# A change to a kernel

A Trainium2 kernel in raw Bass. Each change is traced through the code before it is run; then its result is given, and at the end why.

## The inputs

The reference program's inputs, by name, type and shape:

~~~text
x: float32 [8, 512, 256]
cond_256: float32 [8, 64]
L0_cond_q_right: float32 [4, 64]
L0_cond_spectral_gate: float32 [1, 1, 1, 64]
L0_ffn_W_in: float32 [256, 256]
L0_ffn_b_in: float32 [256]
L0_ffn_W_gate: float32 [256, 8]
L0_ffn_b_gate: float32 [8]
L0_ffn_W1: float32 [8, 256, 1024]
L0_ffn_b1: float32 [8, 1024]
L0_ffn_W2: float32 [8, 1024, 256]
L0_ffn_b2: float32 [8, 256]
L0_ffn_W_out: float32 [256, 256]
L0_ffn_b_out: float32 [256]
~~~

## The kernel

This version passes the check below.

~~~python
import concourse.bass as bass
from concourse import mybir
from contextlib import ExitStack
RMAX = bass.bass_isa.ReduceOp.max
def moe_program(nc, x, cond, q_right, gate, W_in, b_in, W_gate, b_gate, W1, b1, W2, b2, W_out, b_out, out):
    f32, f16, i32 = mybir.dt.float32, mybir.dt.float16, mybir.dt.int32
    ALU, ACT, AX = mybir.AluOpType, mybir.ActivationFunctionType, mybir.AxisListType
    P = 128
    N, D = x.shape
    E, _, F = W1.shape
    KD, KF = D // P, F // P
    NT = N // P
    K = 2
    TS = 256
    H = TS // P
    NTILE = (K * N + E * (TS - 1)) // TS
    NA = NTILE * H
    CH = D // 4
    NCOND = cond.shape[0]
    XG = 4
    OB = 8
    zbuf = nc.dram_tensor("z_by_token", (N, D), f32, kind="Internal").ap()
    ybuf = nc.dram_tensor("y_by_choice", (K * N + NTILE * TS, D), f32, kind="Internal").ap()
    ctx = ExitStack()
    with ctx:
        def sb(name, shape, dt):
            return ctx.enter_context(nc.sbuf_tensor(name, shape, dt))
        def sem(name):
            return ctx.enter_context(nc.semaphore(name))
        bank = [ctx.enter_context(nc.psum_tensor(f"bank{i}", [P, 512], f32)) for i in range(8)]
        FB = [bank[i] for i in (0, 1, 6, 7)]
        XB = [bank[i] for i in (2, 3)]
        YB = [bank[i] for i in (4, 5)]
        w1s = sb("w1s", [P, E, 2, KD, F], f16)
        w2s = sb("w2s", [P, E, 2, KF, D], f16)
        ident = sb("ident", [P, P], f32)
        ones = sb("ones", [P, P], f32)
        ones16 = sb("ones16", [P, P], f16)
        before = sb("before", [P, P], f16)
        mask = sb("mask", [P, CH], f32)
        iota_row = sb("iota_row", [P, P], f32)
        iota_e = sb("iota_e", [P, E], f32)
        choice_id = sb("choice_id", [P, K, NT], f32)
        pad_row = sb("pad_row", [P, NA], f32)
        scan_keep = sb("scan_keep", [P, E, NT], f32)
        qsrc = sb("qsrc", [P, 4 + NCOND + 1], f32)
        winr = sb("winr", [P, KD, D], f32)
        wgr = sb("wgr", [P, KD, E], f32)
        brow = sb("brow", [E * KF + KD, P], f32)
        bgr = sb("bgr", [1, E], f32)
        b2b = sb("b2b", [P, E, D], f32)
        boutb = sb("boutb", [P, D], f32)
        wout = sb("wout", [P, KD, D], f32)
        lq = sb("lq", [P, 4, 4], f32)
        rq = sb("rq", [P, 4, 4], f32)
        coef = sb("coef", [P, 4, 4], f32)
        ctmp = sb("ctmp", [P, 4, 4], f32)
        nrm = sb("nrm", [P, 8, 2], f32)
        qsq = sb("qsq", [P, 16], f32)
        binb = sb("binb", [P, D], f32)
        wg = sb("wg", [P, KD, E], f32)
        bT = sb("bT", [P, E * KF + KD], f32)
        bg = sb("bg", [P, E], f32)
        last1 = w1s[:, E - 1].bitcast(f32).rearrange("p l k f -> p (l k f)")
        last2 = w2s[:, E - 1].bitcast(f32).rearrange("p l k f -> p (l k f)")
        lg, pr, t3 = (last2[:, i * NT * E:(i + 1) * NT * E].rearrange("p (t e) -> p t e", t=NT) for i in range(3))
        oh = last2[:, 3 * NT * E:5 * NT * E].rearrange("p (k t e) -> p k t e", k=K, t=NT)
        tot, incl, sv = (last2[:, i * NT * E:(i + 1) * NT * E].rearrange("p (e t) -> p e t", e=E) for i in (5, 6, 7))
        ohb = w1s[:, E - 1].bitcast(f32).rearrange("p l k f -> p (l k f)").rearrange("p (s i c) -> p s i c", s=2, i=OB)
        oha = sb("oha", [P, 2, OB, NA], f32)
        rt = last1[:, 0:KD * D].rearrange("p (k d) -> p k d", k=KD)
        binrep = last1[:, 512:512 + KD * P].rearrange("p (k d) -> p k d", k=KD)
        xt_sb = last1[:, 1024:2048].rearrange("p (s t k c) -> p s t k c", s=2, t=2, k=KD)
        weff, wefft = (last2[:, i * KD * D:(i + 1) * KD * D].rearrange("p (k d) -> p k d", k=KD) for i in range(2))
        m16 = sb("m16", [P, E, NT], f16)
        mx = sb("mx", [P, 8, NT], f32)
        route = sb("route", [P, K, NT], f32)
        cnt = sb("cnt", [P, 6, E], f32)
        cnti = sb("cnti", [P, 2, E], i32)
        slot = sb("slot", [P, K, NT], f32)
        sloti = sb("sloti", [P, 3, K, NT], i32)
        slotab = sb("slotab", [P, 2, K, NT], f32)
        ptmp = sb("ptmp", [P, NA], f32)
        dst = sb("dst", [P, NA], i32)
        src = sb("src", [P, 2, NA], i32)
        tile_e = sb("tile_e", [1, NTILE], i32)
        te = sb("te", [1, 2, NTILE, E], f32)
        xss = sb("xss", [P, NT // 2], f32)
        xmax = sb("xmax", [P, 2], f32)
        wss = sb("wss", [P, E, 2], f32)
        bss = sb("bss", [P, E], f32)
        sq = sb("sq", [P, E, 2], f32)
        hw = sb("hw", [P, E, 2], i32)
        hk = sb("hk", [P, E, 2], i32)
        s12 = sb("s12", [P, E, 2], i32)
        sqo = sb("sqo", [P, 1 + E], f32)
        ho = sb("ho", [P, 1 + E], i32)
        sx = sb("sx", [P, 2], i32)
        hf = sb("hf", [P, 3, 1 + 2 * E], f32)
        kk = sb("kk", [P, 6, E], f32)
        cbits = sb("cbits", [P, 3, 2, E], i32)
        b1p = sb("b1p", [P, E, KF], f32)
        b1sq = sb("b1sq", [P, E, KF], f32)
        junk = sb("junk", [P, 2048], f16)
        zst = w1s[:, E - 2].bitcast(f32).rearrange("p l k f -> p (l k f)").rearrange("p (s c) -> p s c", s=4)
        zj = w2s[:, E - 2, 0].rearrange("p k d -> p (k d)")[:, 0:2 * D]
        RAW = KD * F
        region = sb("region", [P, 4 * RAW + 2 * XG * D], f32)
        raw1 = region[:, 0:2 * RAW].rearrange("p (s k f) -> p s k f", s=2, k=KD)
        raw2 = region[:, 2 * RAW:4 * RAW].rearrange("p (s k f) -> p s k f", s=2, k=KF)
        xin = region[:, 4 * RAW:4 * RAW + 2 * XG * D].rearrange("p (s t d) -> p s t d", s=2, t=XG)
        gx = region[:, 4 * RAW:4 * RAW + 2 * H * D].rearrange("p (s h d) -> p s h d", s=2, h=H)
        ysb = region[:, 4 * RAW + 2 * H * D:4 * RAW + 4 * H * D].rearrange("p (s h d) -> p s h d", s=2, h=H)
        midf = region[:, 0:KF * TS].rearrange("p (b c) -> p b c", b=4)
        xs = region[:, KF * TS:(KF + 2 * KD) * TS].bitcast(f16).rearrange("p (s l k t) -> p s l k t", s=2, l=2, k=KD)
        mids = region[:, (KF + 2 * KD) * TS:(3 * KF + 2 * KD) * TS].bitcast(f16).rearrange(
            "p (s l b c) -> p s l b c", s=2, l=2, b=4)
        CT = 2
        NS = NT // CT
        SL = 4
        fin = w1s[:].bitcast(f32).rearrange("p e l k f -> p (e l k f)")
        def fin_cut(at, n, pattern, **sizes):
            return fin[:, at * D:(at + n) * D].rearrange(pattern, **sizes)
        yin = fin_cut(0, SL * CT * K, "p (s t k d) -> p s t k d", s=SL, t=CT, k=K)
        xfin = fin_cut(16, SL * CT, "p (s t d) -> p s t d", s=SL, t=CT)
        xb = fin_cut(24, SL * CT, "p (s t d) -> p s t d", s=SL, t=CT)
        osb = fin_cut(32, SL * CT, "p (s t d) -> p s t d", s=SL, t=CT)
        ztok = fin_cut(40, 2 * CT, "p (s t d) -> p s t d", s=2, t=CT)
        y1r = fin_cut(44, 2 * CT, "p (s t d) -> p s t d", s=2, t=CT)
        zt = fin_cut(48, 2 * CT, "p (s t k c) -> p s t k c", s=2, t=CT, k=KD)
        s_q, s_win, s_small, s_late = sem("q_loaded"), sem("win_loaded"), sem("small_loaded"), sem("late_loaded")
        s_x = [sem(f"x_loaded{i}") for i in range(2)]
        s_w1 = [sem(f"w1_loaded{i}") for i in range(2)]
        s_w2 = [sem(f"w2_loaded{i}") for i in range(2)]
        s_const = sem("constants_ready")
        s_pc = sem("pool_chain")
        s_lr = sem("quaternion_tables_ready")
        s_dc = sem("dve_chain")
        s_ac = sem("act_chain")
        s_rep = sem("bias_replicas_ready")
        s_n2 = sem("norm_squares_ready")
        s_root = sem("norm_roots_ready")
        s_rt = sem("rotation_ready")
        s_btp = sem("biases_transposed")
        s_bt = sem("biases_copied")
        s_wep = sem("wefft_product")
        s_we = sem("wefft_copied")
        s_wgp = sem("gate_product")
        s_wg = sem("gate_copied")
        s_xtp = sem("x_transposed")
        s_xt = sem("xt_copied")
        s_zpr, s_zc, s_zsq = sem("z_and_logits_product"), sem("z_copied"), sem("z_squared")
        s_zst = [sem(f"z_stored{i}") for i in range(4)]
        s_ml = sem("logits_less_max")
        s_exp = sem("exp_ready")
        s_m = sem("choices_ready")
        s_rank = sem("ranks_product")
        s_ohe = sem("onehots_compared")
        s_oh = sem("onehots_ready")
        s_ohu = sem("onehots_used")
        s_ohp = sem("onehots_multiplied")
        s_idx = sem("slot_map_ready")
        s_xm = sem("z_norm_ready")
        s_xa = sem("z_norm_max_ready")
        s_sq1, s_sq2 = sem("w1_squared"), sem("w2_squared")
        s_sp, s_s = sem("norms_product"), sem("powers_ready")
        s_wh, s_wl = sem("weights_high"), sem("weights_low")
        s_bsq, s_bsp = sem("b1_squared"), sem("b1_norm_product")
        s_tab = sem("tables_ready")
        s_g = [sem(f"rows_gathered{i}") for i in range(2)]
        s_tp = sem("rows_transposed")
        s_xh, s_xl = sem("rows_high"), sem("rows_low")
        s_mp = sem("mid_product")
        s_mf = sem("mid_relu")
        s_mh, s_mq = sem("mid_high"), sem("mid_split")
        s_yp, s_ys = sem("y_product"), sem("y_ready")
        s_sc = [sem(f"rows_scattered{i}") for i in range(2)]
        s_yi = [sem(f"pairs_loaded{i}") for i in range(SL)]
        s_y1 = sem("first_choice_scaled")
        s_z = sem("choices_mixed")
        s_zp = sem("mix_transposed")
        s_zt = sem("mix_copied")
        s_op = sem("out_product")
        s_xb = sem("x_plus_bias")
        s_o = sem("out_ready")
        s_st = [sem(f"out_stored{i}") for i in range(SL)]
        block = ctx.enter_context(nc.Block())
        x_t = x.rearrange("(t p) d -> p t d", p=P)
        out_t = out.rearrange("(t p) d -> p t d", p=P)
        z_t = zbuf.rearrange("(t p) d -> p t d", p=P)
        y_t = ybuf[0:K * N, :].rearrange("(t p k) d -> p t k d", p=P, k=K)
        NG = NT // XG
        NB = NT * K // OB
        def quarter(e, i):
            if i < 2:
                return raw1[:, e % 2, i, :], w1s[:, e, 0, i, :], w1s[:, e, 1, i, :], s12[:, e, 0:1].bitcast(f32)
            k = slice((i - 2) * KF // 2, (i - 1) * KF // 2)
            return tuple(a.rearrange("p k d -> p (k d)") for a in (raw2[:, e % 2, k], w2s[:, e, 0, k], w2s[:, e, 1, k])
                         ) + (s12[:, e, 1:2].bitcast(f32),)
        def later(i, n):
            return not isinstance(i, int) or i >= n
        def tiles(eng, step):
            for a in range(4):
                step(a, a % 2, a // 2)
            with eng.Fori(2, NTILE // 2) as j:
                step(j * 2, 0, j)
                step(j * 2 + 1, 1, j)
            step(NTILE - 1, 0, NTILE // 2)
        def combine(eng, step):
            for i in range(SL):
                step(i, i, 0)
            with eng.Fori(1, NS // SL) as j:
                for q in range(SL):
                    step(j * SL + q, q, j)
        @block.sync
        def _(sp):
            for half in range(2):
                rows = slice(half * CH, (half + 1) * CH)
                with nc.allow_non_contiguous_dma(reason="a few hundred words, one per channel"):
                    sp.dma_start(qsrc[rows, 0:4], q_right.rearrange("c q -> q c")).then_inc(s_q, 16)
                    sp.dma_start(qsrc[rows, 4:4 + NCOND], cond.rearrange("c q -> q c")).then_inc(s_q, 16)
                    sp.dma_start(qsrc[rows, 4 + NCOND:5 + NCOND], gate.rearrange("c q -> q c")).then_inc(s_q, 16)
            sp.dma_start(winr[:], W_in.rearrange("(k p) n -> p k n", p=P)).then_inc(s_win, 16)
            sp.dma_start(binb[:], b_in.partition_broadcast(P)).then_inc(s_win, 16)
            sp.dma_start(wgr[:], W_gate.rearrange("(k p) n -> p k n", p=P)).then_inc(s_small, 16)
            sp.dma_start(brow[0:E * KF, :], b1.rearrange("e (c p) -> (e c) p", p=P)).then_inc(s_small, 16)
            sp.dma_start(brow[E * KF:E * KF + KD, :], b_in.rearrange("(k p) -> k p", p=P)).then_inc(s_small, 16)
            sp.dma_start(bgr[:], b_gate.rearrange("(a e) -> a e", a=1)).then_inc(s_small, 16)
            def load_x(g):
                if g >= 2:
                    sp.wait_ge(s_xtp, XG // 2 * (g - 1))
                sp.dma_start(xin[:, g % 2], x_t[:, g * XG:(g + 1) * XG, :]).then_inc(s_x[g % 2], 16)
            def load_w1(e):
                if e >= 2:
                    sp.wait_ge(s_wl, 4 * (e - 2) + 2)
                    sp.wait_ge(s_sq1, e - 1)
                sp.dma_start(raw1[:, e % 2], W1[e].rearrange("(k p) f -> p k f", p=P)).then_inc(s_w1[e % 2], 16)
            def load_w2(e):
                if e >= 2:
                    sp.wait_ge(s_sq2, e - 1)
                    sp.wait_ge(s_wl, 4 * (e - 1))
                sp.dma_start(raw2[:, e % 2], W2[e].rearrange("(k p) f -> p k f", p=P)).then_inc(s_w2[e % 2], 16)
            load_x(0)
            load_w1(0)
            load_w2(0)
            load_x(1)
            load_w1(1)
            load_w2(1)
            for g in range(2, NG):
                load_x(g)
                if g % 2 == 0:
                    load_w1(g // 2 + 1)
                    load_w2(g // 2 + 1)
            for e in range(NG // 2 + 1, E):
                load_w1(e)
                load_w2(e)
            sp.dma_start(wout[:], W_out.rearrange("(k p) n -> p k n", p=P)).then_inc(s_late, 16)
            sp.dma_start(b2b[:].rearrange("p e d -> p (e d)"),
                         b2.rearrange("e d -> (e d)").partition_broadcast(P)).then_inc(s_late, 16)
            sp.dma_start(boutb[:], b_out.partition_broadcast(P)).then_inc(s_late, 16)
            sp.wait_ge(s_sc[0], 16 * H * ((NTILE + 1) // 2))
            sp.wait_ge(s_sc[1], 16 * H * (NTILE // 2))
            def load(i, slot):
                if later(i, SL):
                    sp.wait_ge(s_z, i - (SL - 1))
                    sp.wait_ge(s_xb, i - (SL - 1))
                sp.dma_start(yin[:, slot], y_t[:, bass.ds(i * CT, CT)]).then_inc(s_yi[slot], 16)
                sp.dma_start(xfin[:, slot], x_t[:, bass.ds(i * CT, CT), :]).then_inc(s_yi[slot], 16)
            def store(i, slot):
                sp.wait_ge(s_o, i + 1)
                sp.dma_start(out_t[:, bass.ds(i * CT, CT), :], osb[:, slot]).then_inc(s_st[slot], 16)
            for i in range(SL):
                load(i, i)
            with sp.Fori(0, NS // SL - 1) as j:
                for q in range(SL):
                    load(j * SL + (q + SL), q)
                    store(j * SL + q, q)
            for i in range(NS - SL, NS):
                store(i, i % SL)
            for slot in range(SL):
                sp.wait_ge(s_st[slot], 16 * (NS // SL))
        @block.gpsimd
        def _(pool):
            chain = [0]
            def link(ins):
                chain[0] += 1
                ins.then_inc(s_pc, 1)
                pool.wait_ge(s_pc, chain[0])
            g = nc.gpsimd
            link(g.memset(ident[:], 0.0))
            g.affine_select(out=ident[:], in_=ident[:], compare_op=ALU.not_equal, fill=1.0, base=0,
                            pattern=[[-1, P]], channel_multiplier=1)
            link(g.memset(mask[:], 0.0))
            link(g.affine_select(out=mask[:], in_=mask[:], compare_op=ALU.not_equal, fill=1.0, base=0,
                                 pattern=[[-1, CH]], channel_multiplier=1))
            link(g.affine_select(out=mask[:], in_=mask[:], compare_op=ALU.not_equal, fill=1.0, base=-CH,
                                 pattern=[[-1, CH]], channel_multiplier=1))
            link(g.memset(before[:], 0.0))
            link(g.affine_select(out=before[:], in_=before[:], compare_op=ALU.is_ge, fill=1.0, base=0,
                                 pattern=[[-1, P]], channel_multiplier=1))
            g.memset(ones[:], 1.0)
            g.memset(ones16[:], 1.0)
            g.iota(iota_row[:], [[1, P]], base=0, channel_multiplier=0, allow_small_or_imprecise_dtypes=True)
            g.iota(iota_e[:], [[1, E]], base=-E, channel_multiplier=0, allow_small_or_imprecise_dtypes=True)
            g.iota(choice_id[:], [[1, K], [K * P, NT]], base=1, channel_multiplier=K,
                   allow_small_or_imprecise_dtypes=True)
            g.iota(pad_row[:], [[P, NA]], base=K * N + 1, channel_multiplier=1,
                   allow_small_or_imprecise_dtypes=True)
            link(g.memset(scan_keep[:], 1.0))
            g.memset(scan_keep[:, :, 0:1], 0.0).then_inc(s_const, 1)
            pool.wait_ge(s_q, 16 * 6)
            LQ = [[0, -1, -2, -3], [1, 0, -3, 2], [2, 3, 0, -1], [3, -2, 1, 0]]
            RQ = [[0, 1, 2, 3], [-1, 0, -3, 2], [-2, 3, 0, -1], [-3, -2, 1, 0]]
            for table, first, signs in ((lq, 4, LQ), (rq, 0, RQ)):
                for i in range(4):
                    for j in range(4):
                        q = signs[i][j]
                        last = g.tensor_scalar(table[:, i, j:j + 1], qsrc[:, first + abs(q):first + abs(q) + 1],
                                               -1.0 if q < 0 else 1.0, None, ALU.mult)
            last.then_inc(s_lr, 1)
            for i in range(NT // 2):
                pool.wait_ge(s_zc, i + 1)
                pool.dma_start(z_t[:, 2 * i:2 * i + 2, :], zst[:, i % 4].rearrange("p (t d) -> p t d", t=2)
                               ).then_inc(s_zst[i % 4], 16)
            pool.wait_ge(s_xm, 1)
            g.partition_all_reduce(xmax[:, 1:2], xmax[:, 0:1], P, RMAX).then_inc(s_xa, 1)
            for b in range(NB):
                pool.wait_ge(s_ohe, b + 1)
                k, t = divmod(b * OB, NT)
                g.tensor_tensor(oha[:, b % 2], oha[:, b % 2],
                                choice_id[:, k, t:t + OB].unsqueeze(2).to_broadcast([P, OB, NA]),
                                ALU.mult).then_inc(s_oh, 1)
            def gather(a):
                for h in range(H):
                    at = src[:, 1, a * H + h:a * H + h + 1]
                    g.indirect_dma_start(out=gx[:, a % 2, h, :], out_offset=None, in_=zbuf,
                                         in_offset=bass.IndirectOffsetOnAxis(ap=at, axis=0)).then_inc(s_g[a % 2], 16)
            def scatter(a):
                pool.wait_ge(s_ys, a + 1)
                for h in range(H):
                    at = dst[:, a * H + h:a * H + h + 1]
                    g.indirect_dma_start(out=ybuf, out_offset=bass.IndirectOffsetOnAxis(ap=at, axis=0),
                                         in_=ysb[:, a % 2, h, :], in_offset=None).then_inc(s_sc[a % 2], 16)
            pool.wait_ge(s_idx, 1)
            for q in range(4):
                pool.wait_ge(s_zst[q], 16 * (NT // 8))
            gather(0)
            gather(1)
            for a in range(NTILE):
                if a + 2 < NTILE:
                    pool.wait_ge(s_tp, a + 1)
                    gather(a + 2)
                if a:
                    scatter(a - 1)
            scatter(NTILE - 1)
            def add_bias(i, slot, j):
                pool.wait_ge(s_yi[slot], (j + 1) * 32)
                if later(i, SL):
                    pool.wait_ge(s_o, i - (SL - 1))
                g.tensor_tensor(xb[:, slot], xfin[:, slot], boutb[:].unsqueeze(1).to_broadcast([P, CT, D]),
                                ALU.add).then_inc(s_xb, 1)
            combine(pool, add_bias)
        @block.scalar
        def _(act):
            s = nc.scalar
            act.wait_ge(s_n2, 1)
            s.activation(nrm[:, 1, :], nrm[:, 0, :], ACT.Sqrt).then_inc(s_root, 1)
            def z_squares(i):
                act.wait_ge(s_zc, i + 1)
                if i:
                    act.wait_ge(s_zsq, i)
                s.activation(zj[:], zst[:, i % 4], ACT.Square, accum_out=xss[:, i:i + 1]).then_inc(s_zsq, 1)
            def w1_squares(e):
                act.wait_ge(s_w1[e % 2], 16 * (e // 2 + 1))
                if e:
                    act.wait_ge(s_sq2, e)
                s.activation(junk[:], raw1[:, e % 2].rearrange("p k f -> p (k f)"), ACT.Square,
                             accum_out=wss[:, e, 0:1]).then_inc(s_sq1, 1)
            def w2_squares(e):
                act.wait_ge(s_w2[e % 2], 16 * (e // 2 + 1))
                act.wait_ge(s_sq1, e + 1)
                s.activation(junk[:], raw2[:, e % 2].rearrange("p k f -> p (k f)"), ACT.Square,
                             accum_out=wss[:, e, 1:2]).then_inc(s_sq2, 1)
            def piece(e, i):
                if i == 0:
                    act.wait_ge(s_s, e + 1)
                    if e == E - 2:
                        for q in range(4):
                            act.wait_ge(s_zst[q], 16 * (NT // 8))
                raw, high, _, scale = quarter(e, i)
                s.activation(high, raw, ACT.Copy, scale=scale).then_inc(s_wh, 1)
                if i == 1 and e + 1 < E:
                    w1_squares(e + 1)
                if i == 2 and e + 1 < E:
                    w2_squares(e + 1)
            w1_squares(0)
            w2_squares(0)
            for i in range(4):
                piece(0, i)
            for g in range(NG):
                if g:
                    z_squares(2 * g - 1)
                z_squares(2 * g)
                for i in range(2):
                    piece(1 + g // 2, 2 * (g % 2) + i)
            z_squares(2 * NG - 1)
            piece(5, 0)
            act.wait_ge(s_ml, 1)
            s.activation(lg[:], t3[:], ACT.Exp).then_inc(s_exp, 1)
            for e in range(5, E):
                for i in range(1 if e == 5 else 0, 4):
                    if e == E - 1 and i == 0:
                        act.wait_ge(s_ohp, NB)
                    piece(e, i)
            act.wait_ge(s_tab, 1)
            def rows_high(a, par):
                act.wait_ge(s_tp, a + 1)
                s.activation(xs[:, par, 0].rearrange("p k t -> p (k t)"), XB[par][:], ACT.Copy,
                             scale=sx[:, 0:1].bitcast(f32)).then_inc(s_xh, 1)
            def tile(a, par, j):
                e = act.value_load(tile_e[0:1, bass.ds(a, 1)], min_val=0, max_val=E - 1)
                for b in range(4):
                    act.wait_ge(s_mp, a * 4 + (b + 1))
                    if later(a, 1):
                        act.wait_ge(s_mq, a * 4 + (b - 3))
                    for c in range(2):
                        m = s.activation(midf[:, b, c * TS:(c + 1) * TS], FB[b][:, c * TS:(c + 1) * TS], ACT.Relu,
                                         bias=b1p[:, bass.ds(e, 1), 2 * b + c:2 * b + c + 1].rearrange("p e c -> p (e c)"),
                                         scale=cbits[:, 0, 1, bass.ds(e, 1)].bitcast(f32))
                    m.then_inc(s_mf, 1)
                if not isinstance(a, int) or a < NTILE - 1:
                    rows_high(a + 1, 1 - par)
            rows_high(0, 0)
            tiles(act, tile)
            def copy_mix(i, par):
                act.wait_ge(s_zp, i + 1)
                if later(i, 2):
                    act.wait_ge(s_op, i - 1)
                s.activation(zt[:, par].rearrange("p t k c -> p (t k c)"), bank[par][:], ACT.Copy).then_inc(s_zt, 1)
            def scale_first(i, slot, j):
                act.wait_ge(s_yi[slot], (j + 1) * 32)
                if later(i, 2):
                    act.wait_ge(s_z, i - 1)
                for t in range(CT):
                    m = s.activation(y1r[:, slot % 2, t, :], yin[:, slot, t, 0, :], ACT.Copy,
                                     scale=route[:, 0, bass.ds(i * CT + t, 1)])
                m.then_inc(s_y1, 1)
                if later(i, 1):
                    copy_mix(i - 1, (slot + 1) % 2)
            combine(act, scale_first)
            copy_mix(NS - 1, (NS - 1) % 2)
        @block.vector
        def _(dve):
            v = nc.vector
            chain = [0]
            def link(ins):
                chain[0] += 1
                ins.then_inc(s_dc, 1)
                dve.wait_ge(s_dc, chain[0])
            def bc(ap, shape):
                return ap.to_broadcast(shape)
            dve.wait_ge(s_q, 16 * 6)
            link(v.tensor_tensor(qsq[:, 0:4 + NCOND], qsrc[:, 0:4 + NCOND], qsrc[:, 0:4 + NCOND], ALU.mult))
            v.tensor_reduce(nrm[:, 2, 0:1], qsq[:, 0:4], AX.X, ALU.add)
            link(v.tensor_reduce(nrm[:, 2, 1:2], qsq[:, 4:4 + NCOND], AX.X, ALU.add))
            v.tensor_scalar(nrm[:, 0, :], nrm[:, 2, :], 1e-8, None, ALU.add).then_inc(s_n2, 1)
            dve.wait_ge(s_lr, 1)
            for m in range(4):
                to = coef if m == 0 else ctmp
                link(v.tensor_tensor(to[:], bc(lq[:, :, m:m + 1], [P, 4, 4]), bc(rq[:, m:m + 1, :], [P, 4, 4]),
                                     ALU.mult))
                if m:
                    link(v.tensor_tensor(coef[:], coef[:], ctmp[:], ALU.add))
            dve.wait_ge(s_root, 1)
            link(v.reciprocal(nrm[:, 3, :], nrm[:, 1, :]))
            link(v.tensor_tensor(nrm[:, 4, :], nrm[:, 3, :], nrm[:, 0, :], ALU.mult))
            link(v.tensor_tensor(nrm[:, 5, :], nrm[:, 4, :], nrm[:, 1, :], ALU.add))
            link(v.tensor_scalar(nrm[:, 6, :], nrm[:, 5, :], 0.5, None, ALU.mult))
            link(v.reciprocal(nrm[:, 7, :], nrm[:, 6, :]))
            link(v.tensor_tensor(qsq[:, 12:13], nrm[:, 7, 0:1], nrm[:, 7, 1:2], ALU.mult))
            link(v.tensor_tensor(qsq[:, 13:14], qsq[:, 12:13], qsrc[:, 4 + NCOND:5 + NCOND], ALU.mult))
            link(v.tensor_scalar(coef[:], coef[:], qsq[:, 13:14], None, ALU.mult))
            dve.wait_ge(s_const, 1)
            for k in range(KD):
                for half in range(2):
                    rows = slice(half * CH, (half + 1) * CH)
                    for ci in range(4):
                        last = v.tensor_scalar(rt[rows, k, ci * CH:(ci + 1) * CH], mask[rows, :],
                                               coef[rows, 2 * k + half, ci:ci + 1], None, ALU.mult)
            last.then_inc(s_rt, 1)
            dve.wait_ge(s_btp, 1)
            v.tensor_copy(bT[:], bank[7][:, 0:E * KF + KD]).then_inc(s_bt, 1)
            dve.wait_ge(s_bt, 1)
            v.tensor_copy(binrep[:], bc(bT[:, E * KF:E * KF + KD].unsqueeze(2), [P, KD, P])).then_inc(s_rep, 1)
            def x_pair(i):
                dve.wait_ge(s_xtp, i + 1)
                if i >= 2:
                    dve.wait_ge(s_zpr, i - 1)
                v.tensor_copy(xt_sb[:, i % 2].rearrange("p t k c -> p (t k c)"), bank[4 + i % 2][:]).then_inc(s_xt, 1)
            def z_pair(i):
                dve.wait_ge(s_zpr, i + 1)
                if i >= 4:
                    dve.wait_ge(s_zst[i % 4], 16 * (i // 4))
                    dve.wait_ge(s_zsq, i - 3)
                v.tensor_tensor(zst[:, i % 4].rearrange("p (t d) -> p t d", t=2),
                                bank[i % 2][:].rearrange("p (t d) -> p t d", t=2),
                                bc(binb[:].unsqueeze(1), [P, 2, D]), ALU.add).then_inc(s_zc, 1)
            def powers(e):
                dve.wait_ge(s_sp, e + 1)
                link(v.tensor_copy(sq[:, e], bank[2][:, 2 * e:2 * e + 2]))
                link(v.tensor_scalar(hw[:, e], sq[:, e].bitcast(i32), 24, None, ALU.logical_shift_right))
                link(v.tensor_scalar(hk[:, e], hw[:, e], -1.0, 204.0, ALU.mult, ALU.add))
                v.tensor_scalar(s12[:, e], hk[:, e], 23, None, ALU.logical_shift_left).then_inc(s_s, 1)
                dve.wait_ge(s_s, e + 1)
            def piece(e, i):
                if i == 0:
                    powers(e)
                raw, high, low, scale = quarter(e, i)
                dve.wait_ge(s_wh, 4 * e + i + 1)
                v.scalar_tensor_tensor(low, raw, scale, high, ALU.mult, ALU.subtract).then_inc(s_wl, 1)
            x_pair(0)
            x_pair(1)
            for i in range(4):
                piece(0, i)
            dve.wait_ge(s_wep, 1)
            v.tensor_copy(weff.rearrange("p k d -> p (k d)"), bank[1][:])
            v.tensor_copy(wefft.rearrange("p k d -> p (k d)"), bank[6][:]).then_inc(s_we, 1)
            dve.wait_ge(s_wgp, 1)
            v.tensor_copy(wg[:].rearrange("p k e -> p (k e)"), bank[3][:, 0:KD * E])
            v.tensor_copy(bg[:], bank[3][:, 64:64 + E]).then_inc(s_wg, 1)
            for g in range(NG):
                if g:
                    x_pair(2 * g)
                    z_pair(2 * g - 1)
                    x_pair(2 * g + 1)
                z_pair(2 * g)
                for i in range(2):
                    piece(1 + g // 2, 2 * (g % 2) + i)
            z_pair(2 * NG - 1)
            T3 = [P, NT, E]
            def col(i):
                return mx[:, i, :]
            def wide(i):
                return bc(mx[:, i, :].unsqueeze(2), T3)
            def ie():
                return bc(iota_e[:].unsqueeze(1), T3)
            dve.wait_ge(s_zsq, NT // 2)
            v.tensor_reduce(xmax[:, 0:1], xss[:], AX.X, ALU.max).then_inc(s_xm, 1)
            dve.wait_ge(s_zpr, NT // 2)
            dve.wait_ge(s_wg, 1)
            link(v.tensor_tensor(lg[:], bank[6][:, 0:NT * E].rearrange("p (t e) -> p t e", t=NT),
                                 bc(bg[:].unsqueeze(1), T3), ALU.add))
            link(v.tensor_reduce(col(0), lg[:], AX.X, ALU.max))
            v.tensor_tensor(t3[:], lg[:], wide(0), ALU.subtract).then_inc(s_ml, 1)
            piece(5, 0)
            dve.wait_ge(s_exp, 1)
            link(v.tensor_reduce(col(1), lg[:], AX.X, ALU.add))
            link(v.reciprocal(col(2), col(1)))
            link(v.tensor_tensor(pr[:], lg[:], wide(2), ALU.mult))
            for k in range(K):
                link(v.tensor_reduce(col(3 + k), pr[:], AX.X, ALU.max))
                link(v.tensor_tensor(t3[:], pr[:], wide(3 + k), ALU.is_equal))
                link(v.tensor_tensor(t3[:], t3[:], ie(), ALU.mult))
                link(v.tensor_reduce(col(5), t3[:], AX.X, ALU.min))
                link(v.tensor_tensor(oh[:, k], ie(), wide(5), ALU.is_equal))
                if k == 0:
                    link(v.scalar_tensor_tensor(pr[:], oh[:, 0], -2.0, pr[:], ALU.mult, ALU.add))
            v.tensor_tensor(m16[:].rearrange("p e t -> p t e"), oh[:, 0], oh[:, 1], ALU.add).then_inc(s_m, 1)
            piece(5, 1)
            link(v.tensor_tensor(col(5), col(3), col(4), ALU.add))
            link(v.reciprocal(col(6), col(5)))
            link(v.tensor_tensor(route[:], mx[:, 3:5, :], bc(mx[:, 6:7, :], [P, K, NT]), ALU.mult))
            dve.wait_ge(s_rank, 1)
            rk = bank[4][:].rearrange("p (s e t) -> p s e t", s=2, e=E)
            link(v.tensor_copy(tot[:], rk[:, 1]))
            link(v.tensor_tensor_scan(incl[:].rearrange("p e t -> p (e t)"), scan_keep[:].rearrange("p e t -> p (e t)"),
                                      tot[:].rearrange("p e t -> p (e t)"), 0.0, ALU.mult, ALU.add))
            link(v.tensor_scalar(cnti[:, 0, :], incl[:, :, NT - 1], float(TS - 1), None, ALU.add))
            link(v.tensor_scalar(cnti[:, 1, :], cnti[:, 0, :], TS.bit_length() - 1, None, ALU.logical_shift_right))
            link(v.tensor_copy(cnt[:, 0, :], cnti[:, 1, :]))
            link(v.tensor_tensor_scan(cnt[:, 1, :], ones[:, 0:E], cnt[:, 0, :], 0.0, ALU.mult, ALU.add))
            link(v.tensor_tensor(cnt[:, 2, :], cnt[:, 1, :], cnt[:, 0, :], ALU.subtract))
            link(v.tensor_scalar(cnt[:, 3, :], cnt[:, 2, :], float(TS), None, ALU.mult))
            link(v.tensor_tensor(sv[:], incl[:], tot[:], ALU.subtract))
            link(v.tensor_tensor(sv[:], sv[:], rk[:, 0], ALU.add))
            link(v.tensor_tensor(sv[:], sv[:], bc(cnt[:, 3, :].unsqueeze(2), [P, E, NT]), ALU.add))
            for k in range(K):
                link(v.tensor_tensor(t3[:], oh[:, k], sv[:].rearrange("p e t -> p t e"), ALU.mult))
                link(v.tensor_reduce(slot[:, k, :], t3[:], AX.X, ALU.add))
            piece(5, 2)
            link(v.tensor_copy(sloti[:, 0], slot[:]))
            link(v.tensor_scalar(sloti[:, 1], sloti[:, 0], P.bit_length() - 1, None, ALU.logical_shift_right))
            link(v.tensor_scalar(sloti[:, 2], sloti[:, 0], P - 1, None, ALU.bitwise_and))
            link(v.tensor_copy(slotab[:], sloti[:, 1:3]))
            piece(5, 3)
            for b in range(NB):
                k, t = divmod(b * OB, NT)
                if b >= 2:
                    dve.wait_ge(s_ohp, b - 1)
                v.tensor_tensor(oha[:, b % 2], iota_row[:, 0:NA].unsqueeze(1).to_broadcast([P, OB, NA]),
                                slotab[:, 0, k, t:t + OB].unsqueeze(2).to_broadcast([P, OB, NA]),
                                ALU.is_equal).then_inc(s_ohe, 1)
                v.tensor_tensor(ohb[:, b % 2], iota_row[:].unsqueeze(1).to_broadcast([P, OB, P]),
                                slotab[:, 1, k, t:t + OB].unsqueeze(2).to_broadcast([P, OB, P]),
                                ALU.is_equal).then_inc(s_ohu, 1)
                if b % 2:
                    piece(6, b // 2)
            link(v.tensor_tensor(te[:, 0], bc(iota_row[0:1, 0:NTILE].unsqueeze(2), [1, NTILE, E]),
                                 bc(cnt[0:1, 1, :].unsqueeze(1), [1, NTILE, E]), ALU.is_ge))
            link(v.tensor_reduce(te[:, 1, :, 0], te[:, 0], AX.X, ALU.add))
            link(v.tensor_scalar(tile_e[:], te[:, 1, :, 0], float(E - 1), None, ALU.min))
            dve.wait_ge(s_ohp, NB)
            dmap = bank[7][:, 0:NA]
            link(v.scalar_tensor_tensor(ptmp[:], dmap, 0.0, pad_row[:], ALU.is_equal, ALU.mult))
            link(v.scalar_tensor_tensor(dst[:], dmap, -1.0, ptmp[:], ALU.add, ALU.add))
            link(v.tensor_scalar(src[:, 0, :], dmap, -1.0, 0.0, ALU.add, ALU.max))
            v.tensor_scalar(src[:, 1, :], src[:, 0, :], K.bit_length() - 1, None,
                            ALU.logical_shift_right).then_inc(s_idx, 1)
            for i in range(4):
                piece(7, i)
            link(v.tensor_tensor(b1sq[:].rearrange("p e c -> p (e c)"), bT[:, 0:E * KF], bT[:, 0:E * KF], ALU.mult))
            v.tensor_reduce(bss[:], b1sq[:], AX.X, ALU.add).then_inc(s_bsq, 1)
            dve.wait_ge(s_xa, 1)
            v.tensor_copy(sqo[:, 0:1], xmax[:, 1:2])
            dve.wait_ge(s_bsp, 1)
            link(v.tensor_copy(sqo[:, 1:1 + E], bank[2][:, 32:32 + E]))
            link(v.tensor_scalar(ho[:], sqo[:].bitcast(i32), 24, None, ALU.logical_shift_right))
            link(v.tensor_scalar(sx[:, 1:2], ho[:, 0:1], -1.0, 204.0, ALU.mult, ALU.add))
            link(v.tensor_scalar(sx[:, 0:1], sx[:, 1:2], 23, None, ALU.logical_shift_left))
            link(v.tensor_copy(hf[:, 0, 0:1 + E], ho[:]))
            link(v.tensor_copy(hf[:, 1, 0:2 * E], hw[:].rearrange("p e q -> p (e q)")))
            hx, hb = hf[:, 0, 0:1], hf[:, 0, 1:1 + E]
            h12 = hf[:, 1, 0:2 * E].rearrange("p (e q) -> p q e", q=2)
            link(v.tensor_scalar(kk[:, 0, :], h12[:, 0, :], hx, -62.0, ALU.add, ALU.add))
            link(v.tensor_tensor(kk[:, 1, :], kk[:, 0, :], hb, ALU.max))
            link(v.tensor_scalar(kk[:, 2, :], kk[:, 1, :], -1.0, 76.0, ALU.mult, ALU.add))
            link(v.tensor_tensor(kk[:, 3, :], kk[:, 2, :], h12[:, 0, :], ALU.add))
            link(v.tensor_scalar(kk[:, 3, :], kk[:, 3, :], hx, 127.0 - 154.0, ALU.add, ALU.add))
            link(v.tensor_tensor(kk[:, 4, :], h12[:, 1, :], kk[:, 2, :], ALU.subtract))
            link(v.tensor_scalar(kk[:, 4, :], kk[:, 4, :], 127.0 - 77.0, None, ALU.add))
            link(v.tensor_scalar(kk[:, 5, :], kk[:, 2, :], 127.0, None, ALU.add))
            link(v.tensor_scalar(cbits[:, :, 0, :], kk[:, 3:6, :], 1.0, 254.0, ALU.max, ALU.min))
            link(v.tensor_scalar(cbits[:, :, 1, :], cbits[:, :, 0, :], 23, None, ALU.logical_shift_left))
            dve.wait_ge(s_wl, 4 * E)
            dve.wait_ge(s_late, 16 * 3)
            v.tensor_tensor(b1p[:], bT[:, 0:E * KF].rearrange("p (e c) -> p e c", e=E), bc(cbits[:, 2, 1, :].bitcast(f32).unsqueeze(2), [P, E, KF]),
                            ALU.mult).then_inc(s_tab, 1)
            def rows_low(a, par):
                dve.wait_ge(s_xh, a + 1)
                v.scalar_tensor_tensor(xs[:, par, 1].rearrange("p k t -> p (k t)"), XB[par][:],
                                       sx[:, 0:1].bitcast(f32), xs[:, par, 0].rearrange("p k t -> p (k t)"),
                                       ALU.mult, ALU.subtract).then_inc(s_xl, 1)
            def y_out(a, par, before):
                e = dve.value_load(tile_e[0:1, bass.ds(a, 1)], min_val=0, max_val=E - 1)
                dve.wait_ge(s_yp, a + 1)
                if later(a, 2):
                    dve.wait_ge(s_sc[par], before * (16 * H))
                for h in range(H):
                    last = v.scalar_tensor_tensor(ysb[:, par, h, :], YB[par][:, h * D:(h + 1) * D],
                                                  cbits[:, 1, 1, bass.ds(e, 1)].bitcast(f32),
                                                  b2b[:, bass.ds(e, 1), :].rearrange("p e d -> p (e d)"),
                                                  ALU.mult, ALU.add)
                last.then_inc(s_ys, 1)
            def tile(a, par, j):
                for b in range(4):
                    dve.wait_ge(s_mf, a * 4 + (b + 1))
                    v.tensor_copy(mids[:, par, 0, b, :], midf[:, b, :]).then_inc(s_mh, 1)
                    dve.wait_ge(s_mh, a * 4 + (b + 1))
                    v.tensor_tensor(mids[:, par, 1, b, :], midf[:, b, :], mids[:, par, 0, b, :],
                                    ALU.subtract).then_inc(s_mq, 1)
                if not isinstance(a, int) or a < NTILE - 1:
                    rows_low(a + 1, 1 - par)
                if later(a, 1):
                    y_out(a - 1, 1 - par, j if par else j - 1)
            rows_low(0, 0)
            tiles(dve, tile)
            y_out(NTILE - 1, 0, NTILE // 2)
            def finish(i, slot, j):
                dve.wait_ge(s_op, i + 1)
                dve.wait_ge(s_xb, i + 1)
                if later(i, SL):
                    dve.wait_ge(s_st[slot], j * 16)
                v.tensor_tensor(osb[:, slot].rearrange("p t d -> p (t d)"), bank[2 + slot % 2][:],
                                xb[:, slot].rearrange("p t d -> p (t d)"), ALU.add).then_inc(s_o, 1)
            def mix(i, slot, j):
                dve.wait_ge(s_yi[slot], (j + 1) * 32)
                dve.wait_ge(s_y1, i + 1)
                if later(i, 2):
                    dve.wait_ge(s_zp, i - 1)
                for t in range(CT):
                    last = v.scalar_tensor_tensor(ztok[:, slot % 2, t, :], yin[:, slot, t, 1, :],
                                                  route[:, 1, bass.ds(i * CT + t, 1)], y1r[:, slot % 2, t, :],
                                                  ALU.mult, ALU.add)
                last.then_inc(s_z, 1)
                if later(i, 1):
                    finish(i - 1, (slot - 1) % SL, j if slot else j - 1)
            combine(dve, mix)
            finish(NS - 1, SL - 1, NS // SL - 1)
        @block.tensor
        def _(pe):
            mm, tr = nc.tensor.matmul, nc.tensor.transpose
            NR = E * KF + KD
            pe.wait_ge(s_const, 1)
            pe.wait_ge(s_small, 16 * 4)
            tr(bank[7][:, 0:NR], brow[:], ident[0:NR, 0:NR]).then_inc(s_btp, 1)
            def x_pair(i):
                g = 2 * i // XG
                pe.wait_ge(s_x[g % 2], 16 * (g // 2 + 1))
                if i >= 2:
                    pe.wait_ge(s_xt, i - 1)
                for t in range(2):
                    for k in range(KD):
                        last = tr(bank[4 + i % 2][:, (t * KD + k) * P:(t * KD + k + 1) * P],
                                  xin[:, g % 2, (2 * i + t) % XG, k * P:(k + 1) * P], ident[:])
                last.then_inc(s_xtp, 1)
            def norms(e):
                pe.wait_ge(s_sq2, e + 1)
                if e:
                    pe.wait_ge(s_s, e)
                mm(bank[2][:, 2 * e:2 * e + 2], ones[:], wss[:, e], start=True, stop=True).then_inc(s_sp, 1)
            def z_pair(i):
                pe.wait_ge(s_xt, i + 1)
                if i >= 2:
                    pe.wait_ge(s_zc, i - 1)
                for t in range(2):
                    for k in range(KD):
                        mm(bank[6][:, (2 * i + t) * E:(2 * i + t + 1) * E], xt_sb[:, i % 2, t, k, :],
                           wg[:, k, :], start=(k == 0), stop=(k == KD - 1))
                for t in range(2):
                    for k in range(KD):
                        last = mm(bank[i % 2][:, t * D:(t + 1) * D], xt_sb[:, i % 2, t, k, :], weff[:, k, :],
                                  start=(k == 0), stop=(k == KD - 1))
                last.then_inc(s_zpr, 1)
            x_pair(0)
            x_pair(1)
            norms(0)
            pe.wait_ge(s_rt, 1)
            pe.wait_ge(s_win, 16 * 2)
            for ki in range(KD):
                for kj in range(KD):
                    mm(bank[1][:, ki * D:(ki + 1) * D], rt[:, kj, ki * P:(ki + 1) * P], winr[:, kj, :],
                       start=(kj == 0), stop=(kj == KD - 1))
            for kd in range(KD):
                for kj in range(KD):
                    last = mm(bank[6][:, kd * D:(kd + 1) * D], winr[:, kj, kd * P:(kd + 1) * P], rt[:, kj, :],
                              start=(kj == 0), stop=(kj == KD - 1))
            last.then_inc(s_wep, 1)
            pe.wait_ge(s_we, 1)
            for ki in range(KD):
                for kd in range(KD):
                    mm(bank[3][:, ki * E:(ki + 1) * E], wefft[:, kd, ki * P:(ki + 1) * P], wgr[:, kd, :],
                       start=(kd == 0), stop=(kd == KD - 1))
            pe.wait_ge(s_rep, 1)
            for kd in range(KD):
                mm(bank[3][:, 64:64 + E], binrep[:, kd, :], wgr[:, kd, :], start=(kd == 0), stop=False)
            mm(bank[3][:, 64:64 + E], ones[0:1, :], bgr[:], start=False, stop=True).then_inc(s_wgp, 1)
            pe.wait_ge(s_wg, 1)
            for g in range(NG):
                if g:
                    x_pair(2 * g)
                    z_pair(2 * g - 1)
                    x_pair(2 * g + 1)
                z_pair(2 * g)
                if g % 2 == 0:
                    norms(1 + g // 2)
            z_pair(2 * NG - 1)
            norms(5)
            pe.wait_ge(s_m, 1)
            m_et = m16[:].rearrange("p e t -> p (e t)")
            mm(bank[4][:, 0:E * NT], before[:], m_et, start=True, stop=True)
            mm(bank[4][:, E * NT:2 * E * NT], ones16[:], m_et, start=True, stop=True).then_inc(s_rank, 1)
            norms(6)
            for b in range(NB):
                pe.wait_ge(s_oh, b + 1)
                pe.wait_ge(s_ohu, b + 1)
                for q in range(OB):
                    last = mm(bank[7][:, 0:NA], ohb[:, b % 2, q, :], oha[:, b % 2, q, :],
                              start=(b == 0 and q == 0), stop=(b == NB - 1 and q == OB - 1))
                last.then_inc(s_ohp, 1)
            norms(7)
            pe.wait_ge(s_bsq, 1)
            pe.wait_ge(s_s, E)
            mm(bank[2][:, 32:32 + E], ones[:], bss[:], start=True, stop=True).then_inc(s_bsp, 1)
            pe.wait_ge(s_tab, 1)
            def rows_t(a, par, j):
                pe.wait_ge(s_g[par], (j + 1) * (16 * H))
                if later(a, 2):
                    pe.wait_ge(s_xl, a - 1)
                for k in range(KD):
                    for h in range(H):
                        last = tr(XB[par][:, k * TS + h * P:k * TS + (h + 1) * P], gx[:, par, h, k * P:(k + 1) * P],
                                  ident[:])
                last.then_inc(s_tp, 1)
            def w1_at(e, l, k, c):
                return w1s[:, bass.ds(e, 1), l, k, c * P:(c + 1) * P].rearrange("p e f -> p (e f)")
            def w2_at(e, l, c):
                return w2s[:, bass.ds(e, 1), l, c, :].rearrange("p e f -> p (e f)")
            def first_layer(a, par, e):
                pe.wait_ge(s_xl, a + 1)
                for b in range(4):
                    if later(a, 1):
                        pe.wait_ge(s_mf, a * 4 + (b - 3))
                    for c in range(2):
                        o = FB[b][:, c * TS:(c + 1) * TS]
                        for k in range(KD):
                            w = w1_at(e, 0, k, 2 * b + c)
                            mm(o, w, xs[:, par, 0, k, :], start=(k == 0), stop=False)
                            mm(o, w, xs[:, par, 1, k, :], start=False, stop=False)
                            last = mm(o, w1_at(e, 1, k, 2 * b + c), xs[:, par, 0, k, :], start=False,
                                      stop=(k == KD - 1))
                    last.then_inc(s_mp, 1)
            def second_layer(a, par, e):
                if later(a, 2):
                    pe.wait_ge(s_ys, a - 1)
                for b in range(4):
                    pe.wait_ge(s_mq, a * 4 + (b + 1))
                    for c in range(2):
                        f = 2 * b + c
                        for l, w in ((0, 0), (1, 0), (0, 1)):
                            for h in range(H):
                                last = mm(YB[par][:, h * D:(h + 1) * D],
                                          mids[:, par, l, b, c * TS + h * P:c * TS + (h + 1) * P], w2_at(e, w, f),
                                          start=(f == 0 and l == 0 and w == 0 and h == 0),
                                          stop=(f == KF - 1 and w == 1), skip_group_check=True)
                last.then_inc(s_yp, 1)
            def expert(a):
                return pe.value_load(tile_e[0:1, bass.ds(a, 1)], min_val=0, max_val=E - 1)
            def tile(a, par, j):
                first_layer(a, par, expert(a))
                if not isinstance(a, int) or a < NTILE - 1:
                    rows_t(a + 1, 1 - par, j + par)
                if later(a, 1):
                    second_layer(a - 1, 1 - par, expert(a - 1))
            rows_t(0, 0, 0)
            tiles(pe, tile)
            second_layer(NTILE - 1, 0, expert(NTILE - 1))
            def project(i, par):
                pe.wait_ge(s_zt, i + 1)
                if later(i, 2):
                    pe.wait_ge(s_o, i - 1)
                for t in range(CT):
                    for k in range(KD):
                        last = mm(bank[2 + par][:, t * D:(t + 1) * D], zt[:, par, t, k, :], wout[:, k, :],
                                  start=(k == 0), stop=(k == KD - 1))
                last.then_inc(s_op, 1)
            def mix_t(i, slot, j):
                pe.wait_ge(s_z, i + 1)
                if later(i, 2):
                    pe.wait_ge(s_zt, i - 1)
                for t in range(CT):
                    for k in range(KD):
                        last = tr(bank[slot % 2][:, (t * KD + k) * P:(t * KD + k + 1) * P],
                                  ztok[:, slot % 2, t, k * P:(k + 1) * P], ident[:])
                last.then_inc(s_zp, 1)
                if later(i, 1):
                    project(i - 1, (slot + 1) % 2)
            combine(pe, mix_t)
            project(NS - 1, (NS - 1) % 2)
_ARGS = ['x', 'cond_256', 'L0_cond_q_right', 'L0_cond_spectral_gate', 'L0_ffn_W_in', 'L0_ffn_b_in', 'L0_ffn_W_gate',
         'L0_ffn_b_gate', 'L0_ffn_W1', 'L0_ffn_b1', 'L0_ffn_W2', 'L0_ffn_b2', 'L0_ffn_W_out', 'L0_ffn_b_out']
def kernel(**inputs):
    import numpy as _np
    import concourse.bacc as _bacc
    from concourse import mybir as _mybir
    from concourse.bass_utils import run_bass_kernel_spmd as _run
    nc = _bacc.Bacc("TRN2", target_bir_lowering=False, num_devices=1)
    arrays, args = {}, []
    for name in _ARGS:
        a = _np.ascontiguousarray(inputs[name])
        if name == 'x':
            a = a.reshape(-1, a.shape[-1])
        if name == 'L0_cond_spectral_gate':
            a = a.reshape(1, -1)
        arrays[f"in_{name}"] = a
        args.append(nc.dram_tensor(f"in_{name}", a.shape, _mybir.dt.from_np(a.dtype), kind="ExternalInput").ap())
    shape = _np.shape(inputs['x'])
    out = nc.dram_tensor("out_0", (shape[0] * shape[1], shape[2]), _mybir.dt.float32, kind="ExternalOutput").ap()
    moe_program(nc, *args, out)
    r = _run(nc, [arrays], core_ids=[0])
    return r.results[0]["out_0"].reshape(shape)
~~~

## The check

Each version is built for the chip and then run in the instruction-level simulator with its race detector on. The run must end, and the outputs must be finite and agree with the reference within bounds. A version can fail by a data race, a semaphore race, a deadlock, NaN or inf, wrong values, a read of memory that it has not written, or a refusal by the build. The simulator fills memory that was never written with NaN and refuses most reads of bytes that still belong to an earlier tile. The race detector takes semaphore waits and drains, with what follows from them, as order. Queue order serves between TensorE's matmuls and transposes, except in the row-tile case below; on another engine it does not order a compute instruction's write after an earlier compute instruction's read, whatever the distance. It also counts as data races, when nothing orders them, two engines on one PSUM bank and 32-partition quadrant, reads included; two matmuls from different row tiles of one tiling mode into one bank and quadrant; and two Pool instructions in which different Q7 cores both read or both write the same 16 partitions, the cores being counted from each operand's start partition. A wait on an engine's compute instruction covers its earlier compute instructions. Most reads of SBUF or PSUM bytes last written under another tensor's name are refused, padding included.

## Change 1, to the kernel above

~~~diff
--- before.py
+++ after.py
@@ -397,13 +397,11 @@
             w2_squares(0)
             for i in range(4):
                 piece(0, i)
-            for g in range(NG):
-                if g:
-                    z_squares(2 * g - 1)
-                z_squares(2 * g)
-                for i in range(2):
-                    piece(1 + g // 2, 2 * (g % 2) + i)
-            z_squares(2 * NG - 1)
+            for i in range(NT // 2):
+                piece(1 + i // 4, i % 4)
+                if i:
+                    z_squares(i - 1)
+            z_squares(NT // 2 - 1)
             piece(5, 0)
             act.wait_ge(s_ml, 1)
             s.activation(lg[:], t3[:], ACT.Exp).then_inc(s_exp, 1)
@@ -513,30 +511,28 @@
                 v.tensor_scalar(s12[:, e], hk[:, e], 23, None, ALU.logical_shift_left).then_inc(s_s, 1)
                 dve.wait_ge(s_s, e + 1)
             def piece(e, i):
-                if i == 0:
-                    powers(e)
                 raw, high, low, scale = quarter(e, i)
                 dve.wait_ge(s_wh, 4 * e + i + 1)
                 v.scalar_tensor_tensor(low, raw, scale, high, ALU.mult, ALU.subtract).then_inc(s_wl, 1)
             x_pair(0)
             x_pair(1)
+            powers(0)
             for i in range(4):
                 piece(0, i)
+            powers(1)
             dve.wait_ge(s_wep, 1)
             v.tensor_copy(weff.rearrange("p k d -> p (k d)"), bank[1][:])
             v.tensor_copy(wefft.rearrange("p k d -> p (k d)"), bank[6][:]).then_inc(s_we, 1)
             dve.wait_ge(s_wgp, 1)
             v.tensor_copy(wg[:].rearrange("p k e -> p (k e)"), bank[3][:, 0:KD * E])
             v.tensor_copy(bg[:], bank[3][:, 64:64 + E]).then_inc(s_wg, 1)
-            for g in range(NG):
-                if g:
-                    x_pair(2 * g)
-                    z_pair(2 * g - 1)
-                    x_pair(2 * g + 1)
-                z_pair(2 * g)
-                for i in range(2):
-                    piece(1 + g // 2, 2 * (g % 2) + i)
-            z_pair(2 * NG - 1)
+            for i in range(NT // 2):
+                if 1 <= i < NT // 2 - 1:
+                    x_pair(i + 1)
+                piece(1 + i // 4, i % 4)
+                z_pair(i)
+                if i % 4 == 3:
+                    powers(2 + i // 4)
             T3 = [P, NT, E]
             def col(i):
                 return mx[:, i, :]
@@ -593,6 +589,7 @@
             link(v.tensor_scalar(sloti[:, 2], sloti[:, 0], P - 1, None, ALU.bitwise_and))
             link(v.tensor_copy(slotab[:], sloti[:, 1:3]))
             piece(5, 3)
+            powers(6)
             for b in range(NB):
                 k, t = divmod(b * OB, NT)
                 if b >= 2:
@@ -605,6 +602,7 @@
                                 ALU.is_equal).then_inc(s_ohu, 1)
                 if b % 2:
                     piece(6, b // 2)
+            powers(7)
             link(v.tensor_tensor(te[:, 0], bc(iota_row[0:1, 0:NTILE].unsqueeze(2), [1, NTILE, E]),
                                  bc(cnt[0:1, 1, :].unsqueeze(1), [1, NTILE, E]), ALU.is_ge))
             link(v.tensor_reduce(te[:, 1, :, 0], te[:, 0], AX.X, ALU.add))
@@ -755,16 +753,13 @@
                 mm(bank[3][:, 64:64 + E], binrep[:, kd, :], wgr[:, kd, :], start=(kd == 0), stop=False)
             mm(bank[3][:, 64:64 + E], ones[0:1, :], bgr[:], start=False, stop=True).then_inc(s_wgp, 1)
             pe.wait_ge(s_wg, 1)
-            for g in range(NG):
-                if g:
-                    x_pair(2 * g)
-                    z_pair(2 * g - 1)
-                    x_pair(2 * g + 1)
-                z_pair(2 * g)
-                if g % 2 == 0:
-                    norms(1 + g // 2)
-            z_pair(2 * NG - 1)
-            norms(5)
+            norms(1)
+            for i in range(NT // 2):
+                if 1 <= i < NT // 2 - 1:
+                    x_pair(i + 1)
+                z_pair(i)
+                if i % 4 == 3:
+                    norms(2 + i // 4)
             pe.wait_ge(s_m, 1)
             m_et = m16[:].rearrange("p e t -> p (e t)")
             mm(bank[4][:, 0:E * NT], before[:], m_et, start=True, stop=True)
~~~

### Trace

1. Hunks in order.
 - ACT: the g loop becomes 16 trips of `piece(1 + i // 4, i % 4)` then `z_squares(i - 1)`, with `z_squares(15)` after. Touches s_wh, s_zc, s_zsq, s_sq1, s_sq2, zst, zj, xss.
 - DVE `piece`: the `powers(e)` call is removed from i == 0.
 - DVE prologue: `powers(0)` goes before the pieces of expert 0, and `powers(1)` goes after them and before `dve.wait_ge(s_wep, 1)`. Touches bank 2, sq, hw, hk, s12, s_sp, s_s.
 - DVE main loop: 16 trips of x_pair(i+1), piece, z_pair(i), and `powers(2 + i // 4)` when i % 4 == 3.
 - DVE later: `powers(6)` before the one-hot loop and `powers(7)` after it.
 - PE: `norms(1)` directly after `pe.wait_ge(s_wg, 1)`, then 16 trips of x_pair(i+1), z_pair(i), and `norms(2 + i // 4)` when i % 4 == 3. The separate `norms(5)` goes, since i = 15 supplies it.

2. Sizes. The old loops reach expert 4, quarter 3, at g = NG - 1, so NG = 8, NT = 32 and NT // 2 = 16. E = 8, KD = 2, NB = 8. The new pieces run (1,0) to (4,3), the same set as before. x_pair runs for 2 to 15 (i = 1 to 14) after the two in the prologue, so 16 in all.

3. ACT `piece`. `if i == 0: act.wait_ge(s_s, e + 1)`. For (1,0) ACT needs s_s >= 2, so `powers(1)` must have finished. Before that, ACT does w1_squares(1) inside piece(0,1) and w2_squares(1) inside piece(0,2). These need loads of W1[1] and W2[1], which sync issues after load_x(1) with no waits, since e = 1 < 2. s_sq2 therefore reaches 2.

4. DVE prologue. powers(0) waits `s_sp >= 1`. PE supplies it from `norms(0)`, placed after x_pair(0) and x_pair(1), whose loads are free. norms(0) waits s_sq2 >= 1, from ACT's w2_squares(0). This part runs. Pieces (0,0) to (0,3) wait s_wh 1 to 4, and ACT supplies them without further help from DVE. s_wl reaches 4.

5. Next on DVE stands `powers(1)`, whose first line is `dve.wait_ge(s_sp, e + 1)`, here s_sp >= 2. Who gives the second increment? s_sp is incremented only by `norms(e)` on PE. Count so far: norms(0) gives 1. The next norms call in PE's program is `norms(1)`.

6. PE's path to `norms(1)`. After norms(0): `pe.wait_ge(s_rt, 1)`, already given by DVE's rotation block; `pe.wait_ge(s_win, 32)`, given by the loads; then the weff and wefft products with `last.then_inc(s_wep, 1)`. Then `pe.wait_ge(s_we, 1)`. s_we is incremented only by DVE at `v.tensor_copy(wefft..., bank[6][:]).then_inc(s_we, 1)`, and that line stands after `powers(1)` in DVE's stream. After it PE must also pass `pe.wait_ge(s_wg, 1)`, given by DVE's copy of bg, later still.

7. Could another line release either side? On DVE, `dve.wait_ge(s_sp, 2)` blocks everything behind it in its in-order stream, the s_we copy included. On PE, the s_we wait stands before norms(1), and a later matmul cannot signal before that wait is passed. ACT, after piece(0,3), stops at s_s >= 2, which needs powers(1). Pool waits s_zc >= 1, which needs z_pair(0) on DVE. Sync gets load_x(2) (s_xtp >= 2), load_w1(2) (s_wl >= 2) and load_w2(2) (s_wl >= 4), then stops at load_x(3) for s_xtp >= 4, with s_xtp at 2. No engine outside the cycle gives s_sp or s_we. The cycle DVE powers(1) -> PE norms(1) -> PE wait s_we -> DVE copy behind powers(1) is closed, with no dependence on timing.

8. Was it closed in the earlier order? There `powers(1)` was reached through `piece(1, 0)`, after DVE had given s_we and s_wg and after z_pair(0), while PE ran norms(1) after z_pair(0). The cycle comes from moving powers(1) across the s_we and s_wg increments without moving norms(1) likewise.

9. Main loop, briefly, supposing it were reached. Trip i = 1: PE x_pair(2) waits s_xt >= 1, then z_pair(1) waits s_xt >= 2; DVE x_pair(2) waits s_zpr >= 1, from PE's z_pair(0). Trip 4: z_pair(4) on DVE waits s_zsq >= 1, from ACT's z_squares(0) at its trip 1. Trip 14: x_pair(15) waits s_zpr >= 14, from PE's z_pair(13). These agree.

10. Norms in the loop. norms(3) at i = 7 waits s_sq2 >= 4, from w2_squares(3) in piece(2,2), trip 6. load_w2(3) needs s_wl >= 8 (trip 3) and stands behind load_x(4), which needs s_xtp >= 6, from x_pair(5) at trip 4. norms(5) at i = 15 waits s_sq2 >= 6, from piece(4,2) at trip 14; load_w2(5) stands behind load_x(7), which needs s_xtp >= 12, from x_pair(11) at trip 10. No second cycle there.

11. Late hunks. powers(6) needs s_sp >= 7: norms(6) follows s_rank and waits s_sq2 >= 7, from piece(5,2). powers(7) needs norms(7), behind s_ohp's eight groups, which DVE has already fed. Bank 2 writes by norms(e) wait s_s >= e, after the previous DVE read. These close.

12. Before the blocked point, is there a race that would be met first? Moving powers(0) out of piece(0,0) leaves the same instruction order. powers(1) never passes its first wait, so it writes nothing, and PE's writes to banks 1 and 6 precede any reader. Nothing new is accessed before the stop. The forecast is a certain deadlock, with DVE waiting on s_sp for 2 and PE waiting on s_we for 1.

Verdict before the run: it deadlocks (chance of passing: 2 in 100).

### Result

The version deadlocked.

~~~text
DeadlockException: Deadlock detected!
simulate(): machine quiescent with 39 timeline(s) still parked — deadlock:
  core 0 I-1924: parked on SemWait { wait: SyncWait { sync_type: semaphore, id: 147, ant_name: Some("norms_product"), wait_mode: sem_ge_imm, wait_value: Some(2), wait_reg: None }, receive_overhead_ns: 7 }
  core 0 I-2835: parked on SemWait { wait: SyncWait { sync_type: semaphore, id: 122, ant_name: Some("wefft_copied"), wait_mode: sem_ge_imm, wait_value: Some(1), wait_reg: None }, receive_overhead_ns: 29 }
[cut]
~~~

## Trying a fix

Steps 5 to 7 found this: `norms_product` parked at 2 is DVE's `powers(1)`, `wefft_copied` parked at 1 is PE's wait before `norms(1)`. The repair must put `powers(1)` behind both of PE's prerequisites, `s_we` and `s_wg`. The rest of the message is cut.

~~~diff
--- before.py
+++ after.py
@@ -520,5 +520,4 @@
             for i in range(4):
                 piece(0, i)
-            powers(1)
             dve.wait_ge(s_wep, 1)
             v.tensor_copy(weff.rearrange("p k d -> p (k d)"), bank[1][:])
@@ -527,4 +526,5 @@
             v.tensor_copy(wg[:].rearrange("p k e -> p (k e)"), bank[3][:, 0:KD * E])
             v.tensor_copy(bg[:], bank[3][:, 64:64 + E]).then_inc(s_wg, 1)
+            powers(1)
             for i in range(NT // 2):
                 if 1 <= i < NT // 2 - 1:
~~~

DVE now gives `s_we` and `s_wg` before it waits for `s_sp` at 2, so PE reaches `norms(1)`, and ACT then gets `s_s` at 2 for `piece(1, 0)`. The main loop runs for the first time, so a hidden fault there is the risk. Its waits count out: bank 2 stays guarded by `s_s`, `xt_sb` by `s_zpr`, `zst` by `s_zsq` and `s_zst`, and the loads run ahead of their uses. A pass is likely. Chance of passing: 94 in 100.

The patched version passed the check.

The pass confirms that DVE and PE leave the prologue and that the loop and later `powers` calls complete; the patched version was not run on a chip. The patch cures the cycle, giving up only the early place of `powers(1)`, before the weff copies. "The repair must put `powers(1)` behind both" is too strong: `norms(1)` could move ahead of `pe.wait_ge(s_we, 1)` instead, as its own waits need only s_sq2 and s_s, though no run tested that.

## Why change 1 failed

The deciding rule comes from the code and the in-order streams: an increment behind a wait that is never met never happens. In the first kernel `powers(1)` ran inside `piece(1, 0)`, after DVE had given s_we and s_wg, and that order protected these lines.

A chip would hang too (not run). The Trainium skill's page on debugging hangs lists an unsatisfiable set of semaphore waits as a cause.

The trace in hindsight. Steps 5 to 7 decided it and hold; step 7 also rightly found no third engine to release either side. The findings of steps 9 to 11, that the interleaved loop and the later `powers` calls close, stayed unexercised by the failing run. The patched version keeps those lines, so its pass supports their closure in the simulator. The trace named no second fault, and none showed.

To carry over. When a consumer's wait is hoisted on one engine, find the producer's place on the other engine and list every wait in front of it. Check that none of those waits needs, directly or through another engine, an increment that now stands behind the hoisted wait.
